# A change to a kernel

A Trainium2 kernel in raw Bass. Each change is traced through the code before it is run; then its result is given, and at the end why.

## The inputs

The reference program's inputs, by name, type and shape:

~~~text
x: float32 [8, 512, 512]
ctx_1024: float32 [8, 512, 512]
g_xattn: float32 [1]
g_ffn: float32 [1]
L0_xattn_Wq: float32 [512, 512]
L0_xattn_bq: float32 [512]
L0_xattn_Wk: float32 [512, 512]
L0_xattn_bk: float32 [512]
L0_xattn_Wv: float32 [512, 512]
L0_xattn_bv: float32 [512]
L0_xattn_Wo: float32 [512, 512]
L0_xattn_bo: float32 [512]
L0_xattn_w1: float32 [64, 3]
L0_xattn_b1: float32 [64]
L0_xattn_w2: float32 [64, 64]
L0_xattn_b2: float32 [64]
L0_xattn_w3: float32 [1, 64]
L0_xattn_b3: float32 [1]
L0_ffn_w1: float32 [2048, 512]
L0_ffn_w2: float32 [512, 2048]
~~~

## The kernel

This version passes the check below. Parts that the changes do not touch are left out, as marked.

~~~python
import math
from contextlib import ExitStack
import concourse.bass as bass
from concourse import mybir
F32 = mybir.dt.float32
F16 = mybir.dt.float16
F8 = mybir.dt.float8e4
ALU = mybir.AluOpType
ACT = mybir.ActivationFunctionType
AX = mybir.AxisListType
P = 128
B, S, D = 8, 512, 512
H, DK = 16, 32
HID = 2048
DH = 64
T = S // P
C = D // P
KC = HID // P
NB = HID // S
G4 = P // DK
EPS = 1e-5
WSCALE = 64.0
QSCALE = 1.0 / math.sqrt(DK)
LOG_T_MIN, LOG_T_MAX = math.log(0.1), math.log(10.0)
SHIFT = 3 * DK
# ... lines 26 to 34 stand in the diff
    def __init__(self, step, first):
        self.step, self.first = step, first
    def __add__(self, n):
        return Turn(self.step, self.first + n)
    def __sub__(self, n):
        return Turn(self.step, self.first - n)
# ... lines 41 to 48 left out
    def wait_ge(self, semaphore, value):
        if not isinstance(value, Turn):
            self.eng.wait_ge(semaphore, value)
            return
        if value.step not in self.fresh:
            if value.step not in self.multiples:
                self.multiples[value.step] = self.eng.alloc_register(f"turn_times_{value.step}")
            self.eng.reg_mul(self.multiples[value.step], self.turn, value.step)
            self.fresh.add(value.step)
        self.eng.reg_add(self.value, self.multiples[value.step], value.first)
        self.eng.wait_ge(semaphore, self.value)
# ... lines 60 to 62 left out
def bank_uses(has_s, has_p, has_b, has_a):
    def some(stage, count, present=True):
        return [(stage, k) for k in range(count)] if present else []
    uses = some("S", 2, has_s) + some("K", C, has_p) + some("V", T, has_p) + some("W", T, has_b)
    uses += some("X", T, has_p) + some("Q", C, has_p) + some("xq", T, has_b)
    if has_b:
        uses += some("up0", NB)
    uses += some("M", 2, has_a)
    if has_b:
        uses += some("up1", NB)
    if has_a:
        uses += [("M", 2)]
# ... lines 75 to 86 stand in the diff
        8: bank_uses(False, False, True, False)}
USES_ALL = len(USES[1])
STARTS = {-1: 0, 0: len(USES[-1]), 1: len(USES[-1]) + len(USES[0])}
STARTS[7] = STARTS[1] + 6 * USES_ALL
STARTS[8] = STARTS[7] + len(USES[7])
def mm_use(i, stage, k=0):
    if isinstance(i, int) and not 1 <= i <= 6:
        n = STARTS[i] + USES[i][stage, k]
        return n % 2, n // 2
    n = STARTS[1] + USES[1][stage, k]
    return n % 2, (i - 1) * (USES_ALL // 2) + n // 2
def nth(b, per, k):
    return (b + 1) * per + k
class Chain:
    def __init__(self, waits, sem, per, b):
        self.waits, self.sem, self.per, self.base, self.n = waits, sem, per, nth(b, per, 0), 0
    def link(self, instruction):
        instruction.then_inc(self.sem, 1)
        self.n += 1
        self.waits.wait_ge(self.sem, self.base + self.n)
# ... lines 107 to 122 left out
def flamingo_kernel(nc, x, ctxT, g_xattn, g_ffn, WqT, bq, WkT, bk, WvT, bv, WoT, bo,
                    w1T, b1, w2T, b2, w3T, b3, f1T, f2T, out):
    with ExitStack() as ctx:
# ... lines 126 to 131 left out
        vbuf = [sb(f"vbuf{p}", [P, T, D]) for p in range(2)]
# ... lines 133 to 135 left out
        f2 = sb("f2", [P, KC, D], F8)
        region1 = sb("region1", [P, 2, T * S])
        probs = region1[:, :, :].rearrange("p s (g q) -> p s g q", g=G4)
        wstage = region1
        stage_q = region1[:, 0, :].bitcast(F16).rearrange("p (l g n) -> p l g n", l=2, g=C)
        xin = region1[:, 1, :].rearrange("p (t n) -> p t n", t=T)
        xq = region1[:, 1, :].rearrange("p (t n) -> p t n", t=T)
        hq = region1[:, 1, :]
        region2 = sb("region2", [P, 6, S])
# ... lines 145 to 151 stand in the diff
        x_hl = region3[:, :, :].bitcast(F16).rearrange("p s (l n) -> p s l n", l=2)
        xqT = region3[:, :, :].bitcast(F16).rearrange("p s (c n) -> p (s c) n", c=2)
        region4 = sb("region4", [P, T * S])
        xT = region4[:, :].bitcast(F16).rearrange("p (l c n) -> p l c n", l=2, c=C)
        yT = xT
# ... lines 157 to 167 left out
        ones32 = sb("ones32", [P, P])
        bv_row = sb("bv_row", [P, D])
# ... lines 170 to 200 left out
        mrow = sb("mrow", [H * T, P], F16)
# ... lines 202 to 209 left out
        out_scale = sb("out_scale", [P, T])
        def bank(name):
            return ctx.enter_context(nc.psum_tensor(name, [P, S], F32))
        a_ps = [bank(f"a_ps{n}") for n in range(2)]
# ... lines 214 to 219 stand in the diff
        f_in, c_in = ([sem(f"{name}{n}") for n in range(2)] for name in ("f_in", "c_in"))
        x_in, res_in = sem("x_in"), sem("res_in")
        qst_in, kst_in, mrow_in = sem("qst_in"), sem("kst_in"), sem("mrow_in")
        out_done = sem("out_done")
# ... lines 224 to 226 left out
        mm_full = [sem(f"mm_full{n}") for n in range(2)]
        mm_free = [sem(f"mm_free{n}") for n in range(2)]
        per = {}
        def per_batch(name, events):
            s = sem(name)
            per[name] = (s, events)
            return s
# ... lines 234 to 240 left out
        o_norm = per_batch("o_norm", C)
# ... lines 242 to 244 left out
        norm_link = per_batch("norm_link", LINKS_NORM)
        res_ready = per_batch("res_ready", 1)
        mv2_done = per_batch("mv2_done", 1)
        var2_eps = per_batch("var2_eps", 1)
        rstd2_done = per_batch("rstd2_done", 1)
# ... lines 250 to 255 stand in the diff
        x_hi_done = per_batch("x_hi_done", T)
        x_lo_done = per_batch("x_lo_done", T)
        c_half = per_batch("c_half", C)
        c_done = per_batch("c_done", C)
        qk_hi_done = per_batch("qk_hi_done", 2 * C)
# ... lines 261 to 263 left out
        logt_done = per_batch("logt_done", 1)
        expt_done = per_batch("expt_done", 1)
        inv2t_done = per_batch("inv2t_done", 1)
        f_link = per_batch("f_link", LINKS_F)
        hq_done = per_batch("hq_done", T)
# ... lines 269 to 276 stand in the diff
            sp_waits = Waits(sp, stood)
            def at(b):
                return b if isinstance(b, int) else sp_waits.turn * b.step + b.first
            def load_x(b):
                if isinstance(b, int) and b == 1:
                    sp_waits.wait_ge(f_tern, 8)
                elif not (isinstance(b, int) and b == 0):
                    sp_waits.wait_ge(set_used, nth(b - 2, SETS, SETS))
# ... lines 285 to 292 left out
            def stack(b, par):
                for stage, dst, s_in, first in ((stage_k, kst[par], kst_in, 0), (stage_q, qst[par], qst_in, C)):
                    sp_waits.wait_ge(qk_lo_done, nth(b, 2 * C, first + C))
                    for slot, part in enumerate((0, 0, 1) if first == 0 else (0, 1, 0)):
                        for g in range(G4):
                            sp.dma_start(dst[slot * DK:(slot + 1) * DK, g * C:(g + 1) * C, :],
                                         stage[g * DK:(g + 1) * DK, part, :, :]).then_inc(s_in, 16)
            def body(i, par):
                has_a, has_b, has_p = stages(i)
# ... lines 302 to 369 left out
        SMALL_LOADS = 12 * 16
        @block.gpsimd
        def _(pool):
            pool_waits = Waits(pool, stood)
# ... lines 374 to 400 left out
            def inverse_deviation(b, mv, mv_done, with_eps, rstd, done):
# ... lines 402 to 404 left out
                pool_waits.wait_ge(with_eps, nth(b, 1, 1))
                pool.tensor_tensor(rstd[:, :], rstd[:, :], neg_half[:, :], ALU.pow).then_inc(done, 1)
            def body(i, par):
                has_a, has_b, has_p = stages(i)
                if isinstance(i, int) and i == 0:
                    pool_waits.wait_ge(setup_dve, SETUP_STEPS)
                if has_b:
                    pool_waits.wait_ge(res_in, i * 16)
                    for t in range(T):
                        ins = pool.tensor_tensor(xres[:, t, :], xres[:, t, :], bo_row[:, :], ALU.add)
                    ins.then_inc(res_ready, 1)
# ... lines 416 to 422 left out
                def split_qk(n):
                    pool_waits.wait_ge(qk_hi_done, nth(i + 1, 2 * C, n + 1))
                    stage = stage_k if n < C else stage_q
                    pool.tensor_tensor(stage[:, 1, n % C, :], qk32[:, n % 2, :], stage[:, 0, n % C, :],
                                       ALU.subtract).then_inc(qk_lo_done, 1)
                def split_x(t):
                    pool_waits.wait_ge(x_hi_done, nth(i + 1, T, t + 1))
                    pool.tensor_tensor(x_hl[:, t % 2, 1, :], xin[:, t, :], x_hl[:, t % 2, 0, :], ALU.subtract) \
                        .then_inc(x_lo_done, 1)
                if has_p:
                    for n in range(C):
                        split_qk(n)
                    inverse_deviation(i + 1, mv1, mv1_done, var1_eps, rstd1, rstd1_done)
                    split_x(0)
                    split_x(1)
                if has_b:
                    inverse_deviation(i - 1, mv2, mv2_done, var2_eps, rstd2, rstd2_done)
                if has_p:
                    split_x(2)
# ... lines 442 to 447 stand in the diff
            act_waits = Waits(act, stood)
            def weight_hi(n, name):
                act_waits.wait_ge(w_in[name], 16)
                nc.scalar.activation(w_hi[name][:, :, :].rearrange("p c n -> p (c n)"), w_from[name],
                                     ACT.Copy, scale=WSCALE).then_inc(w_hi_done, 1)
            weight_hi(0, "k")
            weight_hi(1, "v")
            act_waits.wait_ge(small_in, SMALL_LOADS)
# ... lines 456 to 458 left out
            def first_exp(b, k):
                n, t = k // T, k % T
                act_waits.wait_ge(a_max, nth(b, H * T, k + 1))
                act_waits.wait_ge(a_stat, nth(b, H * T, k - 1))
                nc.scalar.activation(etile[:, k % 2, :], a_ps[k % 2][:, :], ACT.Exp,
                                     bias=nmax[:, slot_of(n), t:t + 1], scale=1.0).then_inc(a_exp, 1)
            def second_exp(b, s, g):
                slot = slot_of(G4 * (s // T) + g)
                act_waits.wait_ge(b_full, nth(b, H * T, G4 * s + g + 1))
                if s == 0 and g == 0:
                    act_waits.wait_ge(inv2t_done, nth(b, 1, 1))
                if g == 0:
                    act_waits.wait_ge(set_used, nth(b, SETS, s - 1))
                nc.scalar.activation(probs[:, s % 2, g, :], b_ps[g % 2][:, :], ACT.Exp,
                                     scale=inv2t[:, slot:slot + 1]).then_inc(b_exp, 1)
            def body(i, par):
# ... lines 475 to 482 stand in the diff
                        act_waits.wait_ge(f_in[s % 2], 16 * (s // 2 + 1))
                        nc.scalar.activation(wstage[:, s % 2, :], wstage[:, s % 2, :], ACT.Abs,
                                             accum_out=wabs[:, s // 4, s % 4:s % 4 + 1]).then_inc(f_abs, 1)
                def tiles_a(point):
                    for k in dense_tiles(point) if has_a else ():
                        first_exp(i, k)
                def qk_out(n, stage):
                    kq = 1 if n < C else 0
                    bank_n, before = mm_use(i, stage, n % C)
                    act_waits.wait_ge(mm_full[bank_n], before + 1)
                    if n >= 2:
                        act_waits.wait_ge(qk_lo_done, nth(i + 1, 2 * C, n - 1))
                    nc.scalar.activation(qk32[:, n % 2, :], mm_ps[bank_n][:, :], ACT.Identity,
                                         bias=bqk[:, kq, n % C:n % C + 1],
                                         scale=(1.0 if kq else QSCALE) / WSCALE,
                                         accum_out=qksum[1 - par][:, kq * C + n % C:kq * C + n % C + 1]) \
                        .then_inc(mm_free[bank_n], 1)
                if isinstance(i, int) and i == -1:
                    act_waits.wait_ge(bqk_in, 32)
                for n in range(C):
# ... lines 503 to 510 stand in the diff
                    tiles_a(C + 2 * T + n)
                    if has_p:
                        qk_out(C + n, "Q")
                def mlp(n, hid):
                    bank_n, before = mm_use(i, "M", n + 1)
                    act_waits.wait_ge(mm_full[bank_n], before + 1)
                    nc.scalar.activation(hid[:, :], mm_ps[bank_n][0:DH, 0:H], ACT.Gelu,
                                         bias=b12[:, n:n + 1]).then_inc(mm_free[bank_n], 1)
                def gelus(t):
                    if t >= 2:
                        act_waits.wait_ge(hq_done, nth(i - 1, T, t - 1))
                    if t == 1 and has_p:
                        act_waits.wait_ge(qst_in, (i + 2) * 16 * 3 * G4)
                    for n in range(NB):
                        bank_n, before = mm_use(i, f"up{t}", n)
                        act_waits.wait_ge(mm_full[bank_n], before + 1)
                        nc.scalar.activation(hbuf[t % 2][:, n * S:(n + 1) * S], mm_ps[bank_n][:, :],
                                             ACT.Gelu, scale=xmax[:, 3, t:t + 1]).then_inc(mm_free[bank_n], 1)
# ... lines 529 to 541 stand in the diff
                if has_a:
                    mlp(1, hid2)
                if has_b:
                    for t in range(T):
# ... lines 546 to 548 left out
                if has_a:
                    act_waits.wait_ge(logt_done, nth(i, 1, 1))
                    nc.scalar.activation(expt[:, :], logt[:, :], ACT.Exp, scale=-1.0).then_inc(expt_done, 1)
            iterations(act, act_waits, body)
        @block.vector
        def _(dve):
# ... lines 555 to 557 left out
            for g in range(G4):
                vec.memset(qmask[g * DK:(g + 1) * DK, g:g + 1], 1.0).then_inc(setup_dve, 1)
            for p in range(2):
                vec.memset(kst[p][SHIFT:SHIFT + 1, :, :], 1.0).then_inc(setup_dve, 1)
            def weight_lo(n, name):
                dve_waits.wait_ge(w_hi_done, n + 1)
                vec.scalar_tensor_tensor(out=w_lo[name][:, :, :].rearrange("p c n -> p (c n)"),
                                         in0=w_from[name], scalar=WSCALE,
                                         in1=w_hi[name][:, :, :].rearrange("p c n -> p (c n)"),
                                         op0=ALU.mult, op1=ALU.subtract).then_inc(w_lo_done, 1)
# ... lines 568 to 570 left out
            dve_waits.wait_ge(small_in, SMALL_LOADS)
            vec.tensor_scalar(bqk[:, 0, :], bqk[:, 0, :], QSCALE, None, ALU.mult).then_inc(setup_dve, 1)
            for f, factor in enumerate((1.0 / (S * S), -1.0 / S, 1.0 / (S * (S - 1.0) * (S / 2) ** 2))):
                vec.tensor_scalar(w1r[:, f, :], w1r[:, f, :], factor, None, ALU.mult).then_inc(setup_dve, 1)
            vec.tensor_scalar(w3s[:, :], ones32[0:DH, :], w3c[:, 0:1], None, ALU.mult).then_inc(setup_dve, 1)
            dve_waits.wait_ge(setup_tanh, 1)
            vec.tensor_scalar(bo_row[:, :], bo_row[:, :], tg[:, 0:1], None, ALU.mult).then_inc(setup_dve, 1)
            vec.tensor_scalar(tg_w[:, :], tg[:, 0:1], 1.0 / WSCALE, None, ALU.mult).then_inc(setup_dve, 1)
            vec.tensor_scalar(tg[:, 1:2], tg[:, 1:2], 1.0 / 127.0, None, ALU.mult).then_inc(setup_dve, 1)
            weight_lo(2, "q")
            weight_lo(3, "o")
            def row_max(b, k):
                dve_waits.wait_ge(a_full, nth(b, H * T, k + 1))
                vec.tensor_reduce(nmax[:, slot_of(k // T), k % T:k % T + 1], a_ps[k % 2][:, :], AX.X, ALU.max,
                                  negate=True).then_inc(a_max, 1)
            def row_stat(b, k):
                dve_waits.wait_ge(a_exp, nth(b, H * T, k + 1))
                vec.bn_stats(stat[:, slot_of(k // T) * T + k % T, :], etile[:, k % 2, :]).then_inc(a_stat, 1)
            def tile_a(b, k):
                row_max(b, k)
                if k > 0:
                    row_stat(b, k - 1)
            def normalise(b, G):
                c = Chain(dve_waits, norm_link, LINKS_NORM, b)
# ... lines 595 to 608 stand in the diff
                dve_waits.wait_ge(a_stat, nth(b, H * T, H * T))
                total, diff, square, inv = (mstep[:, k, :] for k in range(4))
                c.link(vec.tensor_tensor(total, stat[:, :, 1], stat[:, :, 4], ALU.add))
                c.link(vec.tensor_tensor(diff, stat[:, :, 1], stat[:, :, 4], ALU.subtract))
                c.link(vec.tensor_tensor(diff, diff, diff, ALU.mult))
# ... lines 614 to 627 left out
            def residual(i, t):
# ... lines 629 to 631 left out
                dve_waits.wait_ge(mm_full[bank_n], before + 1)
                vec.scalar_tensor_tensor(out=xres[:, t, :], in0=mm_ps[bank_n][:, :], scalar=tg_w[:, 0:1],
                                         in1=xres[:, t, :], op0=ALU.mult, op1=ALU.add) \
                    .then_inc(mm_free[bank_n], 1)
# ... lines 636 to 639 left out
            def norm_residual(b, c, has_p):
# ... lines 641 to 644 left out
                for t in range(T):
                    ins = vec.tensor_scalar(xq[:, t, :], xres[:, t, :], mv2[:, t, 0:1], rstd2[:, t:t + 1],
                                            ALU.subtract, ALU.mult)
                c.link(ins)
            def quantise_x(b, c):
# ... lines 650 to 653 left out
                for t in range(T):
                    vec.tensor_scalar(xq[:, t, :], xq[:, t, :], xmax[:, 2, t:t + 1], MAGIC,
                                      ALU.mult, ALU.add).then_inc(xq_done, 1)
                c.end()
            def norm_x(i, t, has_b):
                b = i + 1
                if t == 0 and has_b:
                    dve_waits.wait_ge(y_done, nth(i - 1, C, C))
                if t >= 2:
                    bank_n, before = mm_use(i, "X", t - 2)
                    dve_waits.wait_ge(mm_full[bank_n], before + 1)
                vec.tensor_scalar(x_hl[:, t % 2, 0, :], xin[:, t, :], mv1[:, t, 0:1], rstd1[:, t:t + 1],
# ... lines 666 to 676 stand in the diff
                    ins = vec.bn_stats(st6[:, t, :], xin[:, t, :])
                ins.then_inc(p_link, 1)
                dve_waits.wait_ge(p_link, nth(b, 1, 1))
                dve_waits.stand()
                for t in range(T):
                    ins = vec.bn_aggr(mv1[:, t, :], st6[:, t, :])
                ins.then_inc(mv1_done, 1)
            def qk_hi(i, stage_name, n):
                bank_n, before = mm_use(i, stage_name, n)
# ... lines 686 to 701 stand in the diff
                vec.tensor_scalar(logt[:, :], mm_ps[bank_n][:, 0:H], b3s[:, 0:1], LOG_T_MAX,
                                  ALU.add, ALU.min).then_inc(mm_free[bank_n], 1)
# ... lines 704 to 710 stand in the diff
                                      ALU.subtract).then_inc(mm_free[bank_n], 1)
            def quantise_h(i, t):
                b = i - 1
                c = Chain(dve_waits, f_link, LINKS_F, b)
                c.n = 5 * t
                for n in range(NB):
                    bank_n, before = mm_use(i, f"up{t}", n)
                    dve_waits.wait_ge(mm_free[bank_n], before + 1)
                    ins = vec.tensor_reduce(hmax[:, n:n + 1], hbuf[t % 2][:, n * S:(n + 1) * S], AX.X, ALU.max,
                             apply_absolute_value=True)
                c.link(ins)
                c.link(vec.tensor_reduce(hsc[:, 0:1], hmax[:, :], AX.X, ALU.max))
                c.link(vec.tensor_scalar(hsc[:, 1:2], hsc[:, 0:1], EPS, None, ALU.max))
                vec.tensor_scalar(out_scale[:, t:t + 1], hsc[:, 1:2], s2_127[:, 0:1], None, ALU.mult)
                c.link(vec.reciprocal(hsc[:, 2:3], hsc[:, 1:2]))
                c.link(vec.tensor_scalar(hsc[:, 3:4], hsc[:, 2:3], 127.0, None, ALU.mult))
                vec.tensor_scalar(hq, hbuf[t % 2], hsc[:, 3:4], MAGIC, ALU.mult, ALU.add).then_inc(hq_done, 1)
# ... lines 728 to 734 stand in the diff
                dve_waits.wait_ge(mm_full[bank_n], before + 1)
                vec.scalar_tensor_tensor(out=xres[:, t, :], in0=mm_ps[bank_n][:, :], scalar=out_scale[:, t:t + 1],
                                         in1=xres[:, t, :], op0=ALU.mult, op1=ALU.add) \
                    .then_inc(mm_free[bank_n], 1)
            def ternary_scales():
                dve_waits.wait_ge(f_abs, 8)
                vec.tensor_reduce(wsum[:, :], wabs[:, :, :], AX.X, ALU.add).then_inc(f_sum, 1)
                for n in range(2):
                    bank_n, before = mm_use(0, "S", n)
                    dve_waits.wait_ge(mm_full[bank_n], before + 1)
                    vec.tensor_scalar(wmean[:, n:n + 1], mm_ps[bank_n][:, 0:1], 1.0 / (HID * D), EPS,
                                      ALU.mult, ALU.max).then_inc(mm_free[bank_n], 1)
                for n in range(2):
                    bank_n, before = mm_use(0, "S", n)
                    dve_waits.wait_ge(mm_free[bank_n], before + 1)
# ... lines 750 to 752 left out
                vec.tensor_scalar(whalf[:, 1, :], wmean[:, :], 0.5, None, ALU.mult).then_inc(f_sum, 1)
                dve_waits.wait_ge(f_sum, 2)
            def make_ternary(n):
# ... lines 756 to 760 left out
                dve_waits.wait_ge(f_sum, 3 + n)
                vec.scalar_tensor_tensor(out=dst, in0=w, scalar=whalf[:, 1, k:k + 1], in1=dst,
                                         op0=ALU.is_gt, op1=ALU.subtract, saturate=False).then_inc(f_tern, 1)
# ... lines 764 to 772 stand in the diff
                        if s == 9:
                            ternary_scales()
                        if s >= 10:
                            make_ternary(s - 10)
                if isinstance(i, int) and i == 0:
# ... lines 778 to 781 left out
                def tiles_a(point):
                    for k in dense_tiles(point) if has_a else ():
                        tile_a(i, k)
                for n in range(C):
                    tiles_a(n)
                    if has_p:
                        qk_hi(i, "K", n)
                if has_p:
                    stat_x(i + 1)
# ... lines 791 to 797 stand in the diff
                        if t >= 2:
                            norm_x(i, t - 2, has_b)
                if has_b:
# ... lines 801 to 807 left out
                if has_b:
                    c.link(residual_stat(i, T - 1))
                    dve_waits.stand()
                    for t in range(T):
                        ins = vec.bn_aggr(mv2[:, t, :], st6[:, t, :])
# ... lines 813 to 821 stand in the diff
                    tiles_a(C + 2 * T + n)
                    if has_b and n == 2:
                        c.link(vec.tensor_reduce(xmax[:, 0, :], xq[:, :, :], AX.X, ALU.max,
# ... lines 825 to 828 left out
                if has_a:
                    row_stat(i, H * T - 1)
                if has_b:
                    turned_xq(i)
                if has_a:
# ... lines 834 to 853 stand in the diff
                        .then_inc(inv2t_done, 1)
            iterations(dve, dve_waits, body)
        @block.tensor
        def _(pe):
            pe_waits = Waits(pe, stood)
            mat = nc.tensor.matmul
            def take(i, stage, k=0):
                bank_n, before = mm_use(i, stage, k)
                if not (isinstance(before, int) and before == 0):
                    pe_waits.wait_ge(mm_free[bank_n], before)
                return bank_n
            def drained(i, stage, k=0):
                bank_n, before = mm_use(i, stage, k)
                pe_waits.wait_ge(mm_free[bank_n], before + 1)
            def split_product(bank_n, left, right):
                pairs = [(c, l, r) for c in range(C) for l, r in ((0, 0), (0, 1), (1, 0))]
                for c, l, r in pairs:
                    ins = mat(mm_ps[bank_n][:, :], left[l](c), right[r](c),
                              start=(c, l, r) == pairs[0], stop=(c, l, r) == pairs[-1])
                ins.then_inc(mm_full[bank_n], 1)
            def score_a(b, par, k):
                slot, t = slot_of(k // T), k % T
                pe_waits.wait_ge(a_exp, nth(b, H * T, k - 1))
                mat(a_ps[k % 2][:, :], qst[par][0:SHIFT, slot, t * P:(t + 1) * P], kst[par][0:SHIFT, slot, :],
                    start=True, stop=True).then_inc(a_full, 1)
            def score_b(b, par, s, g):
                slot, k = slot_of(G4 * (s // T) + g), s % T
# ... lines 881 to 899 stand in the diff
                has_a, has_b, has_p = stages(i)
                if has_a:
                    pe_waits.wait_ge(qst_in, (i + 1) * (16 * 3 * G4))
                    pe_waits.wait_ge(kst_in, (i + 1) * (16 * 3 * G4))
                if has_b:
# ... lines 905 to 916 stand in the diff
                        pe_waits.wait_ge(f_sum, 1)
                        for k in range(2):
                            bank_n = take(0, "S", k)
# ... lines 920 to 927 stand in the diff
                first = isinstance(i, int) and i == -1
                if has_p:
                    pe_waits.wait_ge(c_done, nth(i + 1, C, C))
                    if first:
                        pe_waits.wait_ge(w_lo_done, 1)
# ... lines 933 to 939 left out
                if first:
                    pe_waits.wait_ge(w_lo_done, 2)
# ... lines 942 to 947 left out
                if has_b:
                    pe_waits.wait_ge(y_done, nth(i - 1, C, C))
# ... lines 950 to 955 left out
                if has_p:
                    for t in range(T):
                        pe_waits.wait_ge(x_lo_done, nth(i + 1, T, t + 1))
                        bank_n = take(i, "X", t)
                        for l in range(2):
                            for c in range(C):
                                ins = nc.tensor.transpose(mm_16[bank_n][:, l * C + c, :],
# ... lines 963 to 974 left out
                def up(t):
                    for n in range(NB):
                        bank_n = take(i, f"up{t}", n)
                        pe_waits.stand()
                        for c in range(C):
                            ins = mat(mm_ps[bank_n][:, :], xqT[:, c, t * P:(t + 1) * P],
                                      f1[:, c, n * S:(n + 1) * S], start=c == 0, stop=c == C - 1)
                        ins.then_inc(mm_full[bank_n], 1)
                def turn(t):
                    pe_waits.wait_ge(hq_done, nth(i - 1, T, t + 1))
                    low = hq.bitcast(F16).rearrange("p (n r) -> p r n", r=2)[:, 0, :]
                    for r in range(2):
                        bank_n = take(i, f"turn{t}", r)
                        for c in range(KC // 2):
                            k = r * (KC // 2) + c
                            ins = nc.tensor.transpose(mm_16[bank_n][:, c, :], low[:, k * P:(k + 1) * P],
                                                      ident16[:, :])
                        ins.then_inc(mm_full[bank_n], 1)
                def down(t):
                    drained(i, f"turn{t}", 0)
                    drained(i, f"turn{t}", 1)
# ... lines 996 to 1002 stand in the diff
                        pe_waits.wait_ge(xq_done, nth(i - 1, T, t + 1))
                        bank_n = take(i, "xq", t)
                        low = xq[:, t, :].bitcast(F16).rearrange("p (n r) -> p r n", r=2)[:, 0, :]
                        for c in range(C):
                            ins = nc.tensor.transpose(mm_16[bank_n][:, c, :], low[:, c * P:(c + 1) * P], ident16[:, :])
                        ins.then_inc(mm_full[bank_n], 1)
                    drained(i, "xq", T - 2)
                    drained(i, "xq", T - 1)
                    up(0)
                if has_a:
                    if isinstance(i, int) and i == 0:
                        pe_waits.wait_ge(setup_dve, SETUP_STEPS)
                    pe_waits.wait_ge(feat_done, nth(i, 1, 1))
                    bank_n = take(i, "M", 0)
                    pe_waits.stand()
                    nc.tensor.transpose(mm_ps[bank_n][0:H * T, 0:P], nmax[:, :, :].rearrange("p h t -> p (h t)"),
                                        ident32[:, :]).then_inc(mm_full[bank_n], 1)
                    bank_n = take(i, "M", 1)
                    for f in range(3):
                        ins = mat(mm_ps[bank_n][0:DH, 0:H], w1r[:, f, :], feat[:, f, :], start=f == 0, stop=f == 2)
                    ins.then_inc(mm_full[bank_n], 1)
                if has_b:
                    up(1)
                if has_a:
                    drained(i, "M", 1)
                    bank_n = take(i, "M", 2)
                    pe_waits.stand()
                    mat(mm_ps[bank_n][0:DH, 0:H], w2s[:, :], hid1[:, :], start=True, stop=True) \
                        .then_inc(mm_full[bank_n], 1)
# ... lines 1032 to 1037 stand in the diff
                        drained(i, "M", 2)
# ... lines 1039 to 1046 stand in the diff
           L0_xattn_w3, L0_xattn_b3, L0_ffn_w1, L0_ffn_w2):
    import numpy as np
    import concourse.bacc as bacc
    from concourse.bass_utils import run_bass_kernel_spmd
    def transposed(a):
        return np.ascontiguousarray(np.swapaxes(np.asarray(a), -1, -2))
    ins = {
# ... lines 1054 to 1072 left out
~~~

## The check

Each version is built for the chip and then run in the instruction-level simulator with its race detector on. The run must end, and the outputs must be finite and agree with the reference within bounds. A version can fail by a data race, a semaphore race, a deadlock, NaN or inf, wrong values, a read of memory that it has not written, or a refusal by the build. The simulator fills memory that was never written with NaN and refuses most reads of bytes that still belong to an earlier tile.

## Change 1, to the kernel above

~~~diff
--- before.py
+++ after.py
@@ -26,9 +26,9 @@
 MAGIC = float(3 * 2 ** 22 + 0x6600)
 OFFSET = 1536.0
 SETS = C * T
-A_SET = 3
-A_POINTS = 4 * T
-A_DENSE = (H * T - A_SET * SETS) // A_POINTS
+A_SETS = 40
+A_DENSE = (2,) * (C + T) + (1,) * (T + C)
+assert A_SETS + sum(A_DENSE) == H * T
 LINKS_NORM, LINKS_W, LINKS_M, LINKS_F = 5 * C, 6, 11, 5 * T
 SETUP_STEPS = G4 + 2 + 8
 class Turn:
@@ -75,12 +75,13 @@
     for t in range(T):
         if has_b:
             uses += some(f"turn{t}", 2)
+            if t > 0:
+                uses += [(f"down{t - 1}", 0)]
             if t + 2 < T:
                 uses += some(f"up{t + 2}", NB)
         if has_a and t == 0:
             uses += [("M", 3)]
-        if has_b:
-            uses += [(f"down{t}", 0)]
+    uses += some(f"down{T - 1}", 1, has_b)
     return {use: n for n, use in enumerate(uses)}
 USES = {-1: bank_uses(False, True, False, False), 0: bank_uses(True, True, False, True),
         1: bank_uses(False, True, True, True), 7: bank_uses(False, False, True, True),
@@ -145,7 +146,7 @@
         stage_k = region2[:, 0:4, :].bitcast(F16).rearrange("p s (r n) -> p (s r) n", r=2) \
             .rearrange("p (l g) n -> p l g n", l=2)
         qk32 = region2[:, 4:6, :]
-        hT = region2[:, 4:6, :].bitcast(F16).rearrange("p s (k n) -> p (s k) n", n=P)
+        hT = [region2[:, s:s + 2, :].bitcast(F16).rearrange("p s (k n) -> p (s k) n", n=P) for s in (4, 2)]
         region3 = sb("region3", [P, 2, S])
         part_pos = region3[:, 0, :]
         part_neg = region3[:, 1, :]
@@ -214,6 +215,7 @@
         b_ps = [bank(f"b_ps{n}") for n in range(2)]
         o_ps, z_ps = bank("o_ps"), bank("z_ps")
         mm_ps = [bank(f"mm_ps{n}") for n in range(2)]
+        oz_ps = [mm_ps, [o_ps, z_ps]]
         mm_16 = [m[:, :].bitcast(F16).rearrange("p (c n) -> p c n", n=P) for m in mm_ps]
         small_in, bqk_in, ident_in = sem("small_in"), sem("bqk_in"), sem("ident_in")
         w_in = {n: sem(f"w{n}_in") for n in "kvqo"}
@@ -250,6 +252,7 @@
         w_link = per_batch("w_link", LINKS_W)
         xq_done = per_batch("xq_done", T)
         p_link = per_batch("p_link", 1)
+        v_done = per_batch("v_done", 1)
         mv1_done = per_batch("mv1_done", 1)
         var1_eps = per_batch("var1_eps", 1)
         rstd1_done = per_batch("rstd1_done", 1)
@@ -269,8 +272,11 @@
         def slot_of(n):
             return (n % G4) * C + n // G4
         def dense_tiles(point):
-            first = A_SET * SETS + A_DENSE * point
-            return range(first, first + A_DENSE)
+            first = A_SETS + sum(A_DENSE[:point])
+            return range(first, first + A_DENSE[point])
+        def set_tiles(s):
+            first = A_SETS * s // SETS
+            return {g: first + g for g in range(A_SETS * (s + 1) // SETS - first)}
         block = ctx.enter_context(nc.Block())
         @block.sync
         def _(sp):
@@ -442,6 +448,14 @@
                     split_x(3)
                     for n in range(C, 2 * C):
                         split_qk(n)
+                    for t in range(T):
+                        if isinstance(i, int) and i == -1 and t == 0:
+                            pool_waits.wait_ge(small_in, SMALL_LOADS)
+                        bank_n, before = mm_use(i, "V", t)
+                        pool_waits.wait_ge(mm_free[bank_n], before + 1)
+                        ins = pool.tensor_tensor(vbuf[1 - par][:, t, :], vbuf[1 - par][:, t, :], bv_row[:, :], ALU.add)
+                        if t == T - 1:
+                            ins.then_inc(v_done, 1)
             iterations(pool, pool_waits, body)
         @block.scalar
         def _(act):
@@ -475,8 +489,8 @@
                 has_a, has_b, has_p = stages(i)
                 for s in range(SETS):
                     for g in range(G4):
-                        if has_a and g < A_SET:
-                            first_exp(i, A_SET * s + g)
+                        if has_a and g in set_tiles(s):
+                            first_exp(i, set_tiles(s)[g])
                         if has_b:
                             second_exp(i - 1, s, g)
                     if isinstance(i, int) and i == 0 and s < 8:
@@ -503,8 +517,20 @@
                     tiles_a(n)
                     if has_p:
                         qk_out(n, "K")
-                for n in range(2 * T):
-                    tiles_a(C + n)
+                for t in range(T):
+                    tiles_a(C + t)
+                    if has_p:
+                        bank_n, before = mm_use(i, "V", t)
+                        act_waits.wait_ge(mm_full[bank_n], before + 1)
+                        nc.scalar.activation(vbuf[1 - par][:, t, :], mm_ps[bank_n][:, :], ACT.Copy,
+                                             scale=1.0 / WSCALE).then_inc(mm_free[bank_n], 1)
+                for t in range(T):
+                    tiles_a(C + T + t)
+                for t in range(T) if has_p else ():
+                    bank_n, before = mm_use(i, "X", t)
+                    act_waits.wait_ge(mm_full[bank_n], before + 1)
+                    nc.scalar.activation(xT[:, :, :, t * P:(t + 1) * P].rearrange("p l c n -> p (l c) n"),
+                                         mm_16[bank_n], ACT.Copy).then_inc(mm_free[bank_n], 1)
                 if isinstance(i, int) and i == -1:
                     act_waits.wait_ge(setup_dve, SETUP_STEPS)
                 for n in range(C):
@@ -529,13 +555,24 @@
                 def hidden_out(t):
                     if t == 0 and has_p:
                         act_waits.wait_ge(qk_lo_done, nth(i + 1, 2 * C, 2 * C))
+                    if t == 1 and has_p:
+                        act_waits.wait_ge(kst_in, (i + 2) * 16 * 3 * G4)
                     bank_n, before = mm_use(i, f"turn{t}", 0)
                     act_waits.wait_ge(mm_full[bank_n], before + 1)
-                    nc.scalar.activation(hT[:, 0:KC // 2, :], mm_16[bank_n], ACT.Copy, bias=-OFFSET) \
+                    nc.scalar.activation(hT[t % 2][:, 0:KC // 2, :], mm_16[bank_n], ACT.Copy, bias=-OFFSET) \
                         .then_inc(mm_free[bank_n], 1)
                 if has_b:
+                    for t in range(1, T, 2):
+                        bank_n, before = mm_use(i, "xq", t)
+                        act_waits.wait_ge(mm_full[bank_n], before + 1)
+                        nc.scalar.activation(xqT[:, :, t * P:(t + 1) * P], mm_16[bank_n][:, 0:C, :], ACT.Copy,
+                                             bias=-OFFSET).then_inc(mm_free[bank_n], 1)
                     gelus(0)
                 if has_a:
+                    bank_n, before = mm_use(i, "M", 0)
+                    act_waits.wait_ge(mm_full[bank_n], before + 1)
+                    nc.scalar.activation(mrow[:, :], mm_ps[bank_n][0:H * T, 0:P], ACT.Copy) \
+                        .then_inc(mm_free[bank_n], 1)
                     mlp(0, hid1)
                 if has_b:
                     gelus(1)
@@ -595,14 +632,14 @@
                 c.n = 5 * G
                 dve_waits.wait_ge(set_used, nth(b, SETS, T * (G + 1)))
                 dve_waits.wait_ge(y_done, nth(b, C, G))
-                c.link(vec.transpose(part_neg, z_ps[:, :]))
+                c.link(vec.transpose(part_neg, oz_ps[G % 2][1][:, :]))
                 c.link(vec.tensor_scalar(zinv[:, :], part_neg.rearrange("p (j c) -> p j c", c=DK)[:, :, 0],
                                          1e-30, None, ALU.max))
                 c.link(vec.reciprocal(zinv[:, :], zinv[:, :]))
                 c.link(vec.transpose(part_neg, zinv[:, :].unsqueeze(2).broadcast_to([P, S // DK, DK])))
-                c.link(vec.scalar_tensor_tensor(out=part_pos, in0=o_ps[:, :], scalar=0.0, in1=part_neg,
+                c.link(vec.scalar_tensor_tensor(out=part_pos, in0=oz_ps[G % 2][0][:, :], scalar=0.0, in1=part_neg,
                                                 op0=ALU.max, op1=ALU.mult))
-                vec.scalar_tensor_tensor(out=part_neg, in0=o_ps[:, :], scalar=0.0, in1=part_neg,
+                vec.scalar_tensor_tensor(out=part_neg, in0=oz_ps[G % 2][0][:, :], scalar=0.0, in1=part_neg,
                                          op0=ALU.min, op1=ALU.mult).then_inc(o_norm, 1)
             def features(b, par):
                 c = Chain(dve_waits, m_link, LINKS_M, b)
@@ -666,11 +703,6 @@
                                   ALU.subtract, ALU.mult)
                 vec.tensor_scalar(xin[:, t, :], xin[:, t, :], mv1[:, t, 0:1], rstd1[:, t:t + 1],
                                   ALU.subtract, ALU.mult).then_inc(x_hi_done, 1)
-            def turned_x(i, t):
-                bank_n, before = mm_use(i, "X", t)
-                dve_waits.wait_ge(mm_full[bank_n], before + 1)
-                vec.tensor_copy(xT[:, :, :, t * P:(t + 1) * P].rearrange("p l c n -> p (l c) n"),
-                                mm_16[bank_n]).then_inc(mm_free[bank_n], 1)
             def stat_x(b):
                 dve_waits.wait_ge(x_in, (b + 1) * 16)
                 for t in range(T):
@@ -686,16 +718,6 @@
                 dve_waits.wait_ge(mm_free[bank_n], before + 1)
                 stage = stage_q if stage_name == "Q" else stage_k
                 vec.tensor_copy(stage[:, 0, n, :], qk32[:, n % 2, :]).then_inc(qk_hi_done, 1)
-            def value_out(i, par, t):
-                bank_n, before = mm_use(i, "V", t)
-                dve_waits.wait_ge(mm_full[bank_n], before + 1)
-                vec.scalar_tensor_tensor(out=vbuf[1 - par][:, t, :], in0=mm_ps[bank_n][:, :],
-                                         scalar=1.0 / WSCALE, in1=bv_row[:, :],
-                                         op0=ALU.mult, op1=ALU.add).then_inc(mm_free[bank_n], 1)
-            def maxima_rows(i):
-                bank_n, before = mm_use(i, "M", 0)
-                dve_waits.wait_ge(mm_full[bank_n], before + 1)
-                vec.tensor_copy(mrow[:, :], mm_ps[bank_n][0:H * T, 0:P]).then_inc(mm_free[bank_n], 1)
             def temperature(i):
                 bank_n, before = mm_use(i, "M", 3)
                 dve_waits.wait_ge(mm_full[bank_n], before + 1)
@@ -704,7 +726,7 @@
                 dve_waits.wait_ge(mm_free[bank_n], before + 1)
                 vec.tensor_scalar(logt[:, :], logt[:, :], LOG_T_MIN, None, ALU.max).then_inc(logt_done, 1)
             def turned_xq(i):
-                for t in range(T):
+                for t in range(0, T, 2):
                     bank_n, before = mm_use(i, "xq", t)
                     dve_waits.wait_ge(mm_full[bank_n], before + 1)
                     vec.tensor_scalar(xqT[:, :, t * P:(t + 1) * P], mm_16[bank_n][:, 0:C, :], OFFSET, None,
@@ -728,7 +750,7 @@
             def turned_h(i, t):
                 bank_n, before = mm_use(i, f"turn{t}", 1)
                 dve_waits.wait_ge(mm_full[bank_n], before + 1)
-                vec.tensor_scalar(hT[:, KC // 2:KC, :], mm_16[bank_n], OFFSET, None, ALU.subtract) \
+                vec.tensor_scalar(hT[t % 2][:, KC // 2:KC, :], mm_16[bank_n], OFFSET, None, ALU.subtract) \
                     .then_inc(mm_free[bank_n], 1)
             def result(i, t):
                 bank_n, before = mm_use(i, f"down{t}")
@@ -764,9 +786,9 @@
             def body(i, par):
                 has_a, has_b, has_p = stages(i)
                 for s in range(SETS):
-                    for g in range(A_SET):
-                        if has_a:
-                            tile_a(i, A_SET * s + g)
+                    for g in range(G4):
+                        if has_a and g in set_tiles(s):
+                            tile_a(i, set_tiles(s)[g])
                         if has_b and g == 0 and s % T == 1 and s > 1:
                             normalise(i - 1, s // T - 1)
                     if isinstance(i, int) and i == 0:
@@ -791,7 +813,6 @@
                 for t in range(T):
                     tiles_a(C + t)
                     if has_p:
-                        value_out(i, par, t)
                         if t == 2:
                             dve_waits.wait_ge(mv1_done, nth(i + 1, 1, 1))
                             dve_waits.wait_ge(rstd1_done, nth(i + 1, 1, 1))
@@ -813,9 +834,8 @@
                     ins.then_inc(mv2_done, 1)
                 if has_p:
                     for t in range(T):
-                        turned_x(i, t)
-                        if t + 2 < T:
-                            norm_x(i, t + 2, has_b)
+                        if t >= 2:
+                            norm_x(i, t, has_b)
                 if has_b:
                     norm_residual(i - 1, c, has_p)
                 for n in range(C):
@@ -834,20 +854,17 @@
                     features(i, par)
                 if has_b:
                     quantise_h(i, 0)
-                if has_a:
-                    maxima_rows(i)
-                if has_b:
-                    turned_h(i, 0)
-                    quantise_h(i, 1)
-                if has_a:
-                    temperature(i)
-                if has_b:
-                    result(i, 0)
-                    for t in range(1, T):
+                for t in range(T):
+                    if has_b:
                         turned_h(i, t)
                         if t + 1 < T:
                             quantise_h(i, t + 1)
-                        result(i, t)
+                        if t > 0:
+                            result(i, t - 1)
+                    if has_a and t == 0:
+                        temperature(i)
+                if has_b:
+                    result(i, T - 1)
                 if has_a:
                     dve_waits.wait_ge(expt_done, nth(i, 1, 1))
                     vec.tensor_scalar(inv2t[:, :], expt[:, :], 0.5 / QSCALE, None, ALU.mult) \
@@ -881,19 +898,24 @@
                 pe_waits.wait_ge(b_exp, nth(b, H * T, G4 * s + g - 1))
                 mat(b_ps[g % 2][:, :], kst[par][0:SHIFT + 1, slot, k * P:(k + 1) * P],
                     qst[par][0:SHIFT + 1, slot, :], start=True, stop=True).then_inc(b_full, 1)
-            def values(b, par, s):
+            def values(i, has_p, b, par, s):
                 G, k = s // T, s % T
                 pe_waits.wait_ge(b_exp, nth(b, H * T, G4 * (s + 1)))
-                if k == 0:
-                    pe_waits.wait_ge(o_norm, nth(b, C, G))
+                if s == 0:
+                    pe_waits.wait_ge(v_done, nth(b, 1, 1))
+                if k == 0 and G > 0:
+                    pe_waits.wait_ge(o_norm, nth(b, C, G - 1))
+                if s == 0:
+                    for stage in (("K", 0), ("K", 1)) if has_p else (("W", 0), ("W", 1)):
+                        take(i, *stage)
                 for g in range(G4):
                     n = G4 * G + g
-                    mat(o_ps[g * DK:(g + 1) * DK, :], vbuf[par][:, k, n * DK:(n + 1) * DK],
+                    mat(oz_ps[G % 2][0][g * DK:(g + 1) * DK, :], vbuf[par][:, k, n * DK:(n + 1) * DK],
                         probs[:, s % 2, g, :], start=k == 0, stop=k == T - 1)
             def denominators(s):
-                k = s % T
+                G, k = s // T, s % T
                 for g in range(G4):
-                    ins = mat(z_ps[g * DK:(g + 1) * DK, :], ones32[:, 0:DK], probs[:, s % 2, g, :],
+                    ins = mat(oz_ps[G % 2][1][g * DK:(g + 1) * DK, :], ones32[:, 0:DK], probs[:, s % 2, g, :],
                               start=k == 0, stop=k == T - 1)
                 ins.then_inc(set_used, 1)
             def body(i, par):
@@ -905,12 +927,12 @@
                     pe_waits.wait_ge(mrow_in, i * 16)
                 for s in range(SETS):
                     for g in range(G4):
-                        if has_a and g < A_SET:
-                            score_a(i, par, A_SET * s + g)
+                        if has_a and g in set_tiles(s):
+                            score_a(i, par, set_tiles(s)[g])
                         if has_b:
                             score_b(i - 1, 1 - par, s, g)
                             if s > 0 and g == 1:
-                                values(i - 1, 1 - par, s - 1)
+                                values(i, has_p, i - 1, 1 - par, s - 1)
                             if s > 0 and g == 3:
                                 denominators(s - 1)
                     if isinstance(i, int) and i == 0 and s == 9:
@@ -920,8 +942,9 @@
                             mat(mm_ps[bank_n][:, 0:1], ones32[:, :], wsum[:, k:k + 1],
                                 start=True, stop=True).then_inc(mm_full[bank_n], 1)
                 if has_b:
-                    values(i - 1, 1 - par, SETS - 1)
+                    values(i, has_p, i - 1, 1 - par, SETS - 1)
                     denominators(SETS - 1)
+                    pe_waits.wait_ge(o_norm, nth(i - 1, C, C - 1))
                 def tiles_a(point):
                     for k in dense_tiles(point) if has_a else ():
                         score_a(i, par, k)
@@ -996,7 +1019,7 @@
                     bank_n = take(i, f"down{t}")
                     pe_waits.stand()
                     for k in range(KC):
-                        ins = mat(mm_ps[bank_n][:, :], hT[:, k, :], f2[:, k, :], start=k == 0, stop=k == KC - 1)
+                        ins = mat(mm_ps[bank_n][:, :], hT[t % 2][:, k, :], f2[:, k, :], start=k == 0, stop=k == KC - 1)
                     ins.then_inc(mm_full[bank_n], 1)
                 if has_b:
                     for t in range(T):
@@ -1032,6 +1055,8 @@
                 for t in range(T):
                     if has_b:
                         turn(t)
+                        if t > 0:
+                            down(t - 1)
                         if t + 2 < T:
                             up(t + 2)
                     if has_a and t == 0:
@@ -1039,8 +1064,8 @@
                         bank_n = take(i, "M", 3)
                         mat(mm_ps[bank_n][:, 0:H], w3s[:, :], hid2[:, :], start=True, stop=True) \
                             .then_inc(mm_full[bank_n], 1)
-                    if has_b:
-                        down(t)
+                if has_b:
+                    down(T - 1)
             iterations(pe, pe_waits, body)
 def kernel(x, ctx_1024, g_xattn, g_ffn, L0_xattn_Wq, L0_xattn_bq, L0_xattn_Wk, L0_xattn_bk, L0_xattn_Wv,
            L0_xattn_bv, L0_xattn_Wo, L0_xattn_bo, L0_xattn_w1, L0_xattn_b1, L0_xattn_w2, L0_xattn_b2,
~~~

### Trace

1. The hunks, in order.
- Constants: `A_SETS`, and `A_DENSE` as a tuple.
- `bank_uses`: each `down{t}` but the last moves one turn later.
- `hT` becomes two buffers, `region2[:,4:6]` and `region2[:,2:4]`.
- `oz_ps` pairs `mm_ps` with `o_ps, z_ps`; `v_done` is new; `dense_tiles` and `set_tiles` spread the tiles.
- Pool adds `bv_row` into `vbuf`.
- ACT takes over the V copy, the X copy, odd `xq` tiles and `mrow`, and waits `kst_in` in `hidden_out(1)`.
- DVE normalises from `oz_ps[G % 2]`, loses four jobs and delays `result`.
- PE: `values` gets new waits, and `down` is delayed.

2. Tile counts. SETS = 16 and H*T = 64. `A_DENSE` sums to 8*2 + 8*1 = 24, and 40 + 24 = 64. `set_tiles(0)` = tiles 0,1; `set_tiles(1)` = 2,3,4; `set_tiles(15)` = 37,38,39; dense point 0 = 40,41; point 15 = 63. All engines share these functions, so each tile occurs once.

3. Does the bank list match PE order? For a full body: K 0-3, V 4-7, W 8-11, X 12-15, Q 16-19, xq 20-23, up0 24-27, M0/M1 28-29, up1 30-33, M2 34, turn0 35-36, up2 37-40, M3 41, turn1 42-43, down0 44, up3 45-48, turn2 49-50, down1 51, turn3 52-53, down2 54, down3 55. PE issues turn(0), up(2), M3, turn(1), down(0), up(3), turn(2), down(1), turn(3), down(2), down(3). The two agree, and 56 is even, so `USES_ALL // 2` is exact.

4. Can the tail deadlock? `take(down0)` needs use 42 freed by `hidden_out(1)`. Use 46 needs 44 freed by `result(0)`, which follows `quantise_h(2)`, which needs only up2. Use 53 needs 51 freed by `result(1)`, after `quantise_h(3)`, which needs up3. Use 43 needs 41 freed by `temperature`, which DVE runs before `turned_h(1)`. No cycle is found. Body 8, without M, keeps the same dependences.

5. `mm_ps` as attention accumulators. At s == 0 PE takes K0 and K1 (W0 and W1 without P), the first two uses, so both banks are empty. G=2 waits `o_norm` at base+1, which `normalise(0)` gives at s=5. G=3 waits base+2, given at s=9. The added `pe_waits.wait_ge(o_norm, nth(i - 1, C, C - 1))` orders normalise(2)'s reads before K0 overwrites. Each quadrant's first matmul has `start=k == 0`. The i=0 use of S has no `values`. Closed.

6. Is `vbuf` complete before it is read? ACT writes `vbuf[1 - par][:, t]` and increments `mm_free`; Pool waits `before + 1`, adds in place in SBUF, and the last add increments `v_done`. `values` at s == 0 waits `v_done` for its batch. In body -1 the target is nth(0,1,1) = 2 after one increment; `p_link` and `mv1_done` have the same shape, so a starting credit must be applied from `per` in left-out lines, and `v_done` is in `per`. The old `values(i-1)` reads of the same buffer precede V in PE order, and matmuls complete in order. `bv_row` is covered in body -1 by `small_in`.

7. X and xq on ACT. ACT frees X0 and X1, so PE can take X2 and X3. `norm_x(2)` waits X0's `mm_full` before rewriting `x_hl`. The ACT write of `xT` follows X's `mm_full`, hence the W reads of `yT`. For xq, DVE frees 0 and 2 and ACT 1 and 3; `drained` on T-2 and T-1 covers all four before `up(0)`. Subtracting 1536 from fp16 is exact in fp32. Operands are PSUM reads and SBUF writes, legal on ACT.

8. `mrow` on ACT. The copy waits M0 full; PE has waited `mrow_in` at the body start, so the older DMA read is over. PE's use 30 needs 28 freed, which ACT does after `gelus(0)`. No cycle.

9. `hT` reuse between tiles. `hidden_out(2)` rewrites `hT[0]` after turn2 full; PE issued down(0) earlier. Tile 3 against down(1) is ordered likewise.

10. `hT[1]` against the K stage. `stage_k` is `region2[:,0:4]`; its part 1 (the low parts) is exactly slots 2 and 3, 4096 bytes. SP reads it in `stack`, the third slot of `(0, 0, 1)`: four DMAs that increment `kst_in`. Two engines write `hT[1]`: ACT columns 0:8 (slot 2), DVE columns 8:16 (slot 3).
ACT is guarded: `act_waits.wait_ge(kst_in, (i + 2) * 16 * 3 * G4)`.
Is DVE? `turned_h(i, 1)` waits only for `mm_full` of `turn1`, r=1, which is use 43.

11. Does use 43 come after the ACT wait by another path? Use 43 needs `hq_done` 2 (from up1's gelus), take 42 (use 40, freed by `gelus(2)`) and take 43 (M3, `temperature`). The ACT loop body is left out, but turn1 needs `gelus(2)`, which is not behind `hidden_out(1)` in any order where that call follows `hidden_out(0)` and `gelus(2)`. Nothing makes use 43 wait for use 42 to be freed. PE's own `kst_in` wait for batch i+1 is in the next body. So no printed `kst_in` wait precedes the DVE write.

12. Does `gelus(1)`'s `qst_in` wait help? It precedes up1's freeing and so turn0 and turn1. It also covers `qk32` for `turned_h(0)`, since SP waited `qk_lo_done` 8 before the Q DMAs. For K, the Q DMAs are issued after the K DMAs on SP. The Trainium skill's DMA page says completion is not FIFO per issuing engine, yet that within one queue of one engine a later completion implies earlier descriptors finished reading. Both families have 32 partitions, so k = 16 on each, and silicon's read may in fact be over. Whether the race detector grants this queue argument is not shown; by semaphores alone the K read and the DVE write are unordered. This stands as a suspicion of a write after read without order, in bodies 1 to 6.

13. The next body's reuse of slots 2 and 3 by `split_qk` follows `qk_hi`, K0 and hence down(3) in PE order. That direction closes.

14. Weighing. Deadlock, bank order, PSUM sharing and `vbuf` close. The open place is `turned_h(i, 1)` writing `region2[:,3,:]` with no wait on `kst_in`, while only ACT's half has one. Values would stay right in practice, since the K stack is issued much earlier. The forecast is that the race detector reports this pair, with a pass as the alternative if it credits same-queue read order.

Verdict before the run: it fails with a data race (chance of passing: 42 in 100).

### Result

The version passed the check.

## Why change 1 passed

A near version deadlocked:

~~~text
DeadlockException: Deadlock detected!
simulate(): machine quiescent with 36 timeline(s) still parked — deadlock:
  core 0 I-1159: parked on SemWait { wait: SyncWait { sync_type: semaphore, id: 130, ant_name: Some("a_max"), wait_mode: sem_ge_imm, wait_value: Some(119), wait_reg: None }, receive_overhead_ns: 4 }
  core 0 I-161: parked on SemWait { wait: SyncWait { sync_type: semaphore, id: 157, ant_name: Some("qk_lo_done"), wait_mode: sem_ge_imm, wait_value: Some(24), wait_reg: None }, receive_overhead_ns: 0 }
[cut]
~~~

From that version to this one:

~~~diff
--- before.py
+++ after.py
@@ -439,4 +439,14 @@
                     for n in range(C):
                         split_qk(n)
+                    inverse_deviation(i + 1, mv1, mv1_done, var1_eps, rstd1, rstd1_done)
+                    split_x(0)
+                    split_x(1)
+                if has_b:
+                    inverse_deviation(i - 1, mv2, mv2_done, var2_eps, rstd2, rstd2_done)
+                if has_p:
+                    split_x(2)
+                    split_x(3)
+                    for n in range(C, 2 * C):
+                        split_qk(n)
                     for t in range(T):
                         if isinstance(i, int) and i == -1 and t == 0:
@@ -447,14 +457,4 @@
                         if t == T - 1:
                             ins.then_inc(v_done, 1)
-                    inverse_deviation(i + 1, mv1, mv1_done, var1_eps, rstd1, rstd1_done)
-                    split_x(0)
-                    split_x(1)
-                if has_b:
-                    inverse_deviation(i - 1, mv2, mv2_done, var2_eps, rstd2, rstd2_done)
-                if has_p:
-                    split_x(2)
-                    split_x(3)
-                    for n in range(C, 2 * C):
-                        split_qk(n)
             iterations(pool, pool_waits, body)
         @block.scalar
~~~

The easiest place to break was Pool's new V bias loop. It waits `mm_free` for each V bank, and ACT releases V tile 3 only after `tiles_a(C + t)` for t = 3.

The near version ran that loop before `inverse_deviation(i + 1, ...)`, which made a cycle:
- Pool waits for V3 to be released.
- ACT must first run `first_exp` on dense point 7, whose tiles are 54 and 55. Tile 54 in body 0 waits `a_max` >= 64 + 55 = 119, the value in the message.
- DVE must first pass its t = 2 wait, `dve_waits.wait_ge(rstd1_done, nth(i + 1, 1, 1))`.
- `rstd1_done` comes from Pool, behind the V loop.

SP's parked `qk_lo_done` 24 = 16 + 8 is the Q stack of batch 1, whose splits stood behind the same loop. The message gives the waits; the cycle is read from the code.

Here `inverse_deviation`, the `split_x` calls and the Q `split_qk` calls precede the V loop. DVE then passes t = 2, computes the maximum for tile 54, and ACT frees V3. `v_done` is needed only when `values` runs at s == 0 of the body after the next, so the late place costs no dependence. The deciding rule comes from the code: each engine stops at its first unmet wait, so a producer another engine needs must not stand behind a wait that depends on work which that engine does only after its own wait for that producer.

On a chip. No chip run of this version is shown, and a pass in the simulator leaves that open.

The trace in hindsight. Step 12 went wrong. It left the K-stage read against `turned_h(i, 1)` open, though it held the facts that close it. `gelus(1)` waits `qst_in` at its full count. That precedes `hq_done` 2, then `turn(1)`, then DVE's write. SP issues the K copies before the Q copies, each over 32 partitions, so k = 16 for both. On each SDMA engine, within one queue, completion of a later descriptor guarantees that an earlier one has finished reading. The K reads are therefore over. The simulator reported no race; how it credits this order is not shown. Step 14's "no wait on `kst_in`" is true but decides nothing.

Step 4 looked for a cycle only in the tail, and step 6 checked `vbuf` for data order without placing Pool's loop among its neighbours. Following V3's release through `tiles_a(C + 3)`, `a_max` and `rstd1_done` would have shown why the loop must stand after `inverse_deviation(i + 1, ...)`. Step 14's "Deadlock ... close" rested on less than that.

To carry over. When work moves to an in-order engine with a new wait, trace that wait back through every engine and check that nothing it needs is produced later on the same engine. Before calling a buffer reuse unordered, follow indirect waits, including full completion of a later DMA on the same queue and the same SDMA engines, which settles earlier reads.
